# A change to a kernel

A Trainium2 kernel in raw Bass. Each change is traced through the code before it is run; then its result is given, and at the end why.

## The inputs

From the reference program:

~~~python
kernel_name = 'mk_audio_tower_d1_tok_audfeat2048_r4_64c16b'
~~~

The reference program's inputs, by name, type and shape:

~~~text
x: float32 [64, 96, 512]
L0_attn_Wq: float32 [2048, 512]
L0_attn_Wk: float32 [512, 512]
L0_attn_Wv: float32 [512, 512]
L0_attn_Wo: float32 [512, 2048]
L0_attn_qn_w: float32 [128]
L0_attn_kn_w: float32 [128]
L0_ffn_w1: float32 [1408, 512]
L0_ffn_w2: float32 [1408, 512]
L0_ffn_w3: float32 [512, 1408]
~~~

## The kernel

This version passes the check below. Parts that the changes do not touch are left out, as marked.

~~~python
import numpy as np
import concourse.bass as bass
from concourse import mybir
from contextlib import ExitStack
FP32 = mybir.dt.float32
F32R = mybir.dt.float32r
F16 = mybir.dt.float16
I32 = mybir.dt.int32
ALU = mybir.AluOpType
ACT = mybir.ActivationFunctionType
AX = mybir.AxisListType
MAX_OP = bass.bass_isa.ReduceOp.max
ADD_OP = bass.bass_isa.ReduceOp.add
B, CH, T = 64, 32, 512
P = 128
GB = P // CH
NG = B // GB
NT = T // P
STEPS = GB * NT
DMA = 16
START = 1
TOK_SCALE = float(np.float32(1.0 / np.sqrt(np.sqrt(32.0)))) ** 2
D = 512
KD = D // P
HEADS, KV, HD = 16, 4, 128
FF = 1408
Q_AT, K_AT, V_AT, O_AT = 0, KD * HEADS * HD, KD * (HEADS + KV) * HD, KD * (HEADS + 2 * KV) * HD
ATTN_W = O_AT + HEADS * D
FFN_W = 3 * KD * FF
ATTN_PARTS = ((Q_AT, K_AT), (K_AT, V_AT), (V_AT, O_AT), (O_AT, ATTN_W))
A_CHUNK, F_CHUNK = 1024, FF
A_CHUNKS, F_CHUNKS = ATTN_W // A_CHUNK, FFN_W // F_CHUNK
LN_EPS, RMS_EPS, GAMMA_EPS = 1e-5, 1e-6, 1e-8
X_SCALE = 2.0 ** 11
class Weights:
    def __init__(self, sb):
        self.attn = sb("attn_slots", [P, (A_CHUNKS + 1) * A_CHUNK])
        self.ffn = sb("ffn_w", [P, FFN_W], F16)
        self.scale = sb("w_scale", [P, 4])
        self.eps_q, self.eps_k = sb("eps_q", [P, 1]), sb("eps_k", [P, 1])
        self.o_unscale = sb("o_unscale", [P, 1])
        self.halves = self.attn[:, :].bitcast(F16)
    def raw(self, c):
        return self.attn[:, (c + 1) * A_CHUNK:(c + 2) * A_CHUNK]
    def half(self, at, n, low):
        c, off = divmod(at, A_CHUNK)
        start = (2 * c + low) * A_CHUNK + off
        return self.halves[:, start:start + n]
    def hi(self, at, n):
        return self.half(at, n, 0)
    def lo(self, at, n):
        return self.half(at, n, 1)
    def ternary(self, c):
        return self.ffn[:, c * F_CHUNK:(c + 1) * F_CHUNK]
LOOK, MAXIMA_AT = 6, 2
def score_ring():
    order = {}
    for period in range(NG + 1):
        rows = [("row", period, k) for k in range(STEPS)] if period < NG else []
        maxima = [("max", period - 1)] if 1 <= period <= NG else []
# ... lines 61 to 67 stand in the diff
        def pb(name):
            return ctx.enter_context(nc.psum_tensor(name, [P, T], FP32))
        def sem(name):
            return ctx.enter_context(nc.semaphore(name))
        NB, NV, NE, NS = 3, 2, 3 * GB, 3
# ... lines 73 to 81 stand in the diff
        max_parts = sb("max_parts", [P, 2, STEPS], F32R)
        max_t = sb("max_t", [2 * STEPS, P])
# ... lines 84 to 92 stand in the diff
        thr_of, nthr_of = sb("w_thr_of", [P, F_CHUNKS]), sb("w_nthr_of", [P, F_CHUNKS])
        S = [pb(f"score_rows{n}") for n in range(NS)]
# ... lines 95 to 112 stand in the diff
        a_scaled, a_hi, a_lo = sem("w_a_scaled"), sem("w_a_hi"), sem("w_a_lo")
        f_below, f_done = sem("w_f_below"), sem("w_f_done")
        ring = score_ring()
# ... lines 116 to 155 stand in the diff
                for part in range(2):
                    row = QP[g % NB][3 * CH + part:3 * CH + part + 1, :, :].bitcast(FP32)
                    sp.dma_start(row, max_t[part * STEPS:(part + 1) * STEPS, :]).then_inc(max_in, DMA)
            def load_attn(c):
                if c >= NA:
# ... lines 161 to 262 stand in the diff
                for u in range(2, STEPS + 2):
                    if u < STEPS:
                        exps(g, u)
# ... lines 266 to 276 stand in the diff
                n = ring["row", g, k]
                dve.wait_ge(s_full, n + 1)
                nc.vector.reduce_max(row_max[:, g % 2, k:k + 1], S[n % NS][:, :], AX.X).then_inc(s_free, 1)
            def split_maxima(g):
                dve.wait_ge(s_free, ring["row", g, STEPS - 1] + 1)
                if g > 0:
                    dve.wait_ge(s_full, ring["max", g - 1] + 1)
                nc.vector.tensor_scalar(max_parts[:, 0, :], row_max[:, g % 2, :], -1.0, None, ALU.mult
                                        ).then_inc(max_split, 1)
                dve.wait_ge(max_split, 2 * g + 1)
                nc.vector.scalar_tensor_tensor(max_parts[:, 1, :], row_max[:, g % 2, :], -1.0,
                                               max_parts[:, 0, :].bitcast(FP32), ALU.mult, ALU.subtract
                                               ).then_inc(max_split, 1)
            def take_transposed(g):
                n = ring["max", g]
                dve.wait_ge(s_full, n + 1)
                if g > 0:
# ... lines 294 to 330 stand in the diff
                                            ).then_inc(folded, 1)
                steps = [0]
                def link(ins):
                    steps[0] += 1
# ... lines 335 to 341 stand in the diff
                link(nc.vector.tensor_scalar(W.scale[:, :], tmp[:, :], 2.0 ** 10, None, ALU.mult))
                link(nc.vector.tensor_tensor(tmp[:, :], W.scale[:, :], W.scale[:, :], ALU.mult))
                link(nc.vector.tensor_scalar(W.eps_q[:, :], tmp[:, 0:1], HD * RMS_EPS * X_SCALE ** 2, None, ALU.mult))
                link(nc.vector.tensor_scalar(W.eps_k[:, :], tmp[:, 1:2], RMS_EPS * X_SCALE ** 2, None, ALU.mult))
                link(nc.vector.tensor_tensor(tmp[:, 0:1], pow2[:, 2:3], pow2[:, 3:4], ALU.mult))
                link(nc.vector.tensor_scalar(W.o_unscale[:, :], tmp[:, 0:1], 2.0 ** -15, None, ALU.mult))
                for m, (lo, hi) in enumerate(ATTN_PARTS):
                    n = (hi - lo) // A_CHUNK
                    last = nc.vector.tensor_copy(scale_of[:, lo // A_CHUNK:hi // A_CHUNK],
                                                 W.scale[:, m:m + 1].to_broadcast([P, n]))
                link(last)
                link(nc.vector.tensor_scalar(tmp[:, 0:3], fsum_all[:, :], 1.0 / (FF * D), GAMMA_EPS, ALU.mult, ALU.add))
                for m in range(3):
                    of = slice(m * KD, (m + 1) * KD)
                    mean = tmp[:, m:m + 1].to_broadcast([P, KD])
# ... lines 357 to 370 stand in the diff
            for k in range(STEPS):
                maximum(0, k)
            split_maxima(0)
            for k in range(EARLY):
                maximum(1, k)
                if k == TAKE:
                    take_transposed(0)
            for g in range(NG):
                if g == MEASURED:
                    scales()
                if g + 1 < NG:
                    for k in range(EARLY, STEPS):
                        maximum(g + 1, k)
                    split_maxima(g + 1)
                for k in range(EARLY):
                    if g + 2 < NG:
# ... lines 387 to 399 stand in the diff
                if n >= NS:
                    pe.wait_ge(s_free, n - NS + 1)
                return S[n % NS]
# ... lines 403 to 409 stand in the diff
            def transpose_maxima(g):
                pe.wait_ge(max_split, 2 * (g + 1))
                bank = enter_ring(ring["max", g])
                nc.tensor.matmul(bank[0:2 * STEPS, 0:P], max_parts[:, :, :].bitcast(FP32), ident[:, :],
                                 start=True, stop=True).then_inc(s_full, 1)
            def cols(g, u):
                n = STEPS * g + u
                i, b = u // GB, u % GB
                if u == 0:
                    pe.wait_ge(max_in, 2 * DMA * (g + 1))
                if n >= 3:
# ... lines 421 to 440 stand in the diff
                if u >= MAX_AT and g + 2 < NG:
                    rows(g + 2, u - MAX_AT)
                if u == MAX_AT + TAKE and g + 1 < NG:
                    transpose_maxima(g + 1)
                if u < STEPS:
# ... lines 446 to 453 stand in the diff
                rows(0, k)
            for k in range(LOOK):
                rows(1, k)
                if k == TAKE:
                    transpose_maxima(0)
            cols(0, 0)
            cols(0, 1)
# ... lines 461 to 466 stand in the diff
BT = P // SEQ
G = HEADS // KV
KF = FF // P
V_SHIFT = 2.0 ** -16
def blocks(nc, W, h1, tables_in, norm_in, mask_in, ident_in, out):
    with ExitStack() as ctx:
        def sb(name, shape, dt=FP32):
            return ctx.enter_context(nc.sbuf_tensor(name, shape, dt))
        def sem(name):
            return ctx.enter_context(nc.semaphore(name))
        PROJ = [ctx.enter_context(nc.psum_tensor(f"proj{n}", [P, D], FP32)) for n in range(2)]
        TR = [ctx.enter_context(nc.psum_tensor(f"transposed{n}", [P, D], FP32)) for n in range(2)]
        FB = [ctx.enter_context(nc.psum_tensor(f"ffn_sum{n}", [P, D], FP32)) for n in range(BT)]
        SCORES = TR[1]
        ffn_w = W.ffn
# ... lines 482 to 509 left out
        rden = sb("row_sums_inv", [P, HEADS])
# ... lines 511 to 519 left out
        const_in, const_set = sem("b_const_in"), sem("b_const_set")
        ln_in, res_in, out_done = sem("b_ln_in"), sem("b_res_in"), sem("b_out_done")
        ln1_var, ln1_rstd, ln1 = sem("b_ln1_var"), sem("b_ln1_rstd"), sem("b_ln1")
        ln2_var, ln2_rstd, ln2 = sem("b_ln2_var"), sem("b_ln2_rstd"), sem("b_ln2")
        xt, x_hi, x_lo = sem("b_xt"), sem("b_x_hi"), sem("b_x_lo")
        proj, squared, ssum, roped_a, roped_b = (sem("b_proj"), sem("b_squared"), sem("b_ssum"), sem("b_roped_a"),
                                                 sem("b_roped_b"))
        added, mean_sq, rms, q_ready, v_out = (sem("b_added"), sem("b_mean_sq"), sem("b_rms"), sem("b_q_ready"),
                                               sem("b_v_out"))
        qkt, qkt_out = sem("b_qkt"), sem("b_qkt_out")
        scored, masked, sub, exped, probs = (sem("b_scored"), sem("b_masked"), sem("b_sub"), sem("b_exped"),
                                             sem("b_probs"))
        soft = sem("b_soft")
        ln1_self, ln2_self = sem("b_ln1_self"), sem("b_ln2_self")
        taken, pt_out, pv, c_hi, c_lo = sem("b_taken"), sem("b_pt_out"), sem("b_pv"), sem("b_c_hi"), sem("b_c_lo")
        o_sum, h2_done = sem("b_o_sum"), sem("b_h2_done")
        xt2, x2_hi, x2_lo = sem("b_xt2"), sem("b_x2_hi"), sem("b_x2_lo")
        f1, tanhed, gated, hid_hi, hid_lo = (sem("b_f1"), sem("b_tanhed"), sem("b_gated"), sem("b_hid_hi"),
                                             sem("b_hid_lo"))
        w3, o_out = sem("b_w3"), sem("b_o_out")
        NPROJ = 2 + KV
        FG = [range(0, 4), range(4, 8), range(8, KF)]
        NF = len(FG)
# ... lines 543 to 553 left out
        def bcast(ap, shape, at):
            return ap.unsqueeze(at).to_broadcast(shape)
# ... lines 556 to 560 left out
        def _(sp):
            sp.dma_start(h_ln[:, :], h1[0:P, :]).then_inc(ln_in, DMA)
            for dst, src in ((tables[:, :, :], tables_in), (norm_w[:, :, :], norm_in), (mask[:, :], mask_in),
                             (ident[:, :], ident_in)):
                sp.dma_start(dst, src).then_inc(const_in, DMA)
            def body(n, attn, ffn):
                if attn and not (isinstance(n, int) and n + 1 >= NTT):
                    sp.wait_ge(ln1, n + 1)
                    sp.dma_start(h_ln[:, :], h1[bass.ds((n + 1) * P, P), :]).then_inc(ln_in, DMA)
                if attn:
                    sp.wait_ge(h2_done, n)
                    sp.dma_start(h_res[:, :], h1[bass.ds(n * P, P), :]).then_inc(res_in, DMA)
                if ffn:
                    sp.wait_ge(o_out, n + START)
                    sp.dma_start(out[bass.ds((n - 1) * P, P), :], o_tile[:, :]).then_inc(out_done, DMA)
            over_tiles(sp, body)
            sp.wait_ge(out_done, DMA * NTT + START)
        @block.gpsimd
        def _(pool):
# ... lines 580 to 582 left out
            def rope_sum(n, c):
                pool.wait_ge(roped_b, 5 * n + c + 1)
                nc.gpsimd.tensor_tensor(rope[:, c, :], ra[c % 2][:, :], rb[c % 2][:, :], ALU.add).then_inc(added, 1)
                pool.wait_ge(mean_sq, 5 * n + c + 1)
                of = slice(G * c, G * c + G)
                nc.gpsimd.tensor_tensor(rr[:, of], ms[:, of], minus_half[:, 0:G], ALU.pow).then_inc(rms, 1)
# ... lines 589 to 591 left out
                nc.gpsimd.tensor_tensor(view, view, bcast(rr[:, of], [P, G, HD], 2), ALU.mult).then_inc(q_ready, 1)
# ... lines 593 to 595 left out
            def body(n, attn, ffn):
                if not attn:
# ... lines 598 to 606 left out
        def _(act):
            def take_x(n):
                act.wait_ge(xt, n + 1)
                nc.scalar.copy(xh[:, :], TR[0][:, :]).then_inc(x_hi, 1)
# ... lines 611 to 615 left out
            def tanh(n, f):
                w = len(FG[f]) * P
                act.wait_ge(f1, 2 * NF * n + 2 * f + 1)
                act.wait_ge(gated, NF * n + f + START)
                nc.scalar.activation(th[:, 0:w], FB[2 * (f % 2)][:, 0:w], ACT.Tanh, scale=0.5 / X_SCALE
                                     ).then_inc(tanhed, 1)
            def hidden_hi(n, f):
                tiles = FG[f]
                act.wait_ge(gated, NF * n + f + 1 + START)
                nc.scalar.mul(hh[:, tiles[0]:tiles[-1] + 1, :].rearrange("p k t -> p (k t)"),
                              hid[:, 0:len(tiles) * P], 2.0 ** -6).then_inc(hid_hi, 1)
            def take_qk(n, c):
                act.wait_ge(qkt, 5 * n + c + 1)
                src = TR[c % 2][:, :]
                if c == 0:
                    nc.scalar.copy(kT[:, :, :].rearrange("p h t -> p (h t)"), src).then_inc(qkt_out, 1)
                else:
                    nc.scalar.copy(qT[:, c - 1, :].rearrange("p (b g t) -> p g b t", g=G, b=BT),
# ... lines 634 to 636 left out
            def body(n, attn, ffn):
                last = isinstance(n, int) and n + 1 >= NTT
                if attn:
                    for c in range(1, KV):
                        square(n, c)
                if ffn:
                    act.wait_ge(xt2, n)
                    nc.scalar.copy(x2h[:, :], TR[1][:, :]).then_inc(x2_hi, 1)
                if attn:
# ... lines 646 to 648 left out
                for f in range(NF):
                    for m in range(2):
                        if ffn and m == 0:
                            tanh(n - 1, f)
                        if attn:
                            for c in TRANSPOSE_AT.get((f, m), []):
                                take_qk(n, c)
                        if attn and (f, m) == (NF - 1, 1):
                            act.wait_ge(sub, n + 1)
                            nc.scalar.activation(pr[:, :, :], sd[:, :, :], ACT.Exp).then_inc(exped, 1)
                        if ffn and m == 1:
                            hidden_hi(n - 1, f)
                if attn:
                    if not last:
                        take_x(n + 1)
                    act.wait_ge(pv, n + 1)
                    for b in range(BT):
                        nc.scalar.copy(context(ch, b), weighed(b)).then_inc(c_hi, 1)
                    if not last:
# ... lines 668 to 670 left out
        def _(dve):
            for start in (o_out, gated, out_done):
                dve.sem_inc(start, START)
            nc.vector.memset(minus_half[:, :], -0.5).then_inc(const_set, 1)
            def ln_stats(n, m, src, var_done, self_sem):
# ... lines 676 to 680 left out
                nc.vector.tensor_scalar(var[:, m, :], mv[:, m, 1:2], LN_EPS, X_SCALE ** -2, ALU.add, ALU.mult
                                        ).then_inc(var_done, 1)
            def ln_apply(n, m, src, dst, rstd_done, done):
                dve.wait_ge(rstd_done, n + 1)
                nc.vector.tensor_scalar(dst, src, mv[:, m, 0:1], rstd[:, m, :], ALU.subtract, ALU.mult
                                        ).then_inc(done, 1)
            def x_low(n):
                dve.wait_ge(x_hi, n + 1)
                nc.vector.tensor_tensor(xl[:, :], TR[0][:, :], xh[:, :], ALU.subtract).then_inc(x_lo, 1)
            def rotate(n, c):
# ... lines 691 to 698 left out
                nc.vector.tensor_tensor(a, y, bcast(tables[:, w, :], [P, G, HD], 1), ALU.mult).then_inc(roped_a, 1)
                nc.vector.tensor_tensor(b[:, :, 0:half], y[:, :, half:HD],
                                        bcast(tables[:, w + 1, 0:half], [P, G, half], 1), ALU.mult
# ... lines 702 to 705 left out
                nc.vector.tensor_reduce(ss[:, G * c:G * c + G], sq[c % 2][:, :].rearrange("p (h d) -> p h d", d=HD),
                                        AX.X, ALU.add).then_inc(ssum, 1)
                dve.wait_ge(ssum, 5 * n + c + 1)
                of = slice(G * c, G * c + G)
# ... lines 710 to 712 left out
                else:
                    nc.vector.tensor_scalar(ms[:, of], ss[:, of], W.eps_q[:, :], None, ALU.add).then_inc(mean_sq, 1)
            def gate(n, f):
                w = len(FG[f]) * P
                dve.wait_ge(tanhed, NF * n + f + 1)
                dve.wait_ge(f1, 2 * NF * n + 2 * f + 2)
                nc.vector.scalar_tensor_tensor(hid[:, 0:w], th[:, 0:w], 1.0, FB[2 * (f % 2) + 1][:, 0:w],
                                               ALU.add, ALU.mult).then_inc(gated, 1)
            def hidden_lo(n, f):
                tiles = FG[f]
                dve.wait_ge(hid_hi, NF * n + f + 1)
# ... lines 724 to 727 left out
                dve.wait_ge(hid_lo, NF * n + f + 1)
            def context_lo(n, b):
                dve.wait_ge(c_hi, BT * n + b + 1)
                nc.vector.tensor_tensor(context(cl, b), weighed(b), context(ch, b), ALU.subtract).then_inc(c_lo, 1)
            dve.wait_ge(ln_in, DMA)
            ln_stats(0, 0, h_ln[:, :], ln1_var, ln1_self)
            dve.wait_ge(const_in, 4 * DMA)
# ... lines 735 to 740 left out
            def body(n, attn, ffn):
                last = isinstance(n, int) and n + 1 >= NTT
# ... lines 743 to 749 left out
                if ffn:
                    dve.wait_ge(x2_hi, n)
                    nc.vector.tensor_tensor(x2l[:, :], TR[1][:, :], x2h[:, :], ALU.subtract).then_inc(x2_lo, 1)
                if attn:
                    rotate(n, KV)
                    if not last:
                        dve.wait_ge(ln_in, DMA * (n + 2))
# ... lines 757 to 762 left out
                def link(ins):
                    step[0] += 1
                    ins.then_inc(soft, 1)
                    dve.wait_ge(soft, 5 * n + step[0])
# ... lines 767 to 771 left out
                if attn:
# ... lines 773 to 775 left out
                    nc.vector.tensor_tensor(sd[:, :, :], sm[:, :, :], bcast(mx[:, :], [P, HEADS, SEQ], 2),
                                            ALU.subtract).then_inc(sub, 1)
# ... lines 778 to 797 left out
                if ffn:
                    dve.wait_ge(w3, n)
                    dve.wait_ge(out_done, DMA * (n - 1) + START)
                    nc.vector.scalar_tensor_tensor(o_tile[:, :], PROJ[1][:, :], 2.0 ** -6, h2[:, :], ALU.mult, ALU.add
                                                   ).then_inc(o_out, 1)
                if attn:
# ... lines 804 to 810 left out
                    dve.wait_ge(res_in, DMA * (n + 1))
                    nc.vector.scalar_tensor_tensor(h2[:, :], PROJ[1][:, :], W.o_unscale[:, :], h_res[:, :], ALU.mult,
                                                   ALU.add).then_inc(h2_done, 1)
# ... lines 814 to 817 left out
        def _(pe):
            pe.wait_ge(const_in, 4 * DMA)
            def transpose(dst, src, last_sem):
                for k in range(KD):
                    t = nc.tensor.transpose(dst[:, k * P:(k + 1) * P], src[:, k * P:(k + 1) * P], ident[:, :])
                t.then_inc(last_sem, 1)
            def split_products(dst, pairs, done):
# ... lines 825 to 828 left out
                t.then_inc(done, 1)
            def project(n, c):
# ... lines 831 to 844 left out
                for k in range(KD):
                    at = (K_AT + k * KV * HD if c == 0 else V_AT + k * KV * HD if c == NPROJ - 1
# ... lines 847 to 858 left out
            def gate_products(n, f, m):
# ... lines 860 to 864 left out
                if f == 2:
                    pe.wait_ge(gated, NF * n + 1 + START)
                for j, t in enumerate(FG[f]):
                    for k in range(KD):
                        at = (m * KD + k) * FF + t * P
                        w = ffn_w[:, at:at + P]
                        dst = FB[2 * (f % 2) + m][:, j * P:(j + 1) * P]
# ... lines 872 to 889 left out
            def down_products(n, tiles):
# ... lines 891 to 896 left out
                for k in tiles:
                    if k == 0 or k in (FG[1][0], FG[2][0]):
                        f = [g[0] for g in FG].index(k)
                        pe.wait_ge(hid_hi, NF * n + f + 1)
                        pe.wait_ge(hid_lo, NF * n + f + 1)
                    at = 2 * KD * FF + k * D
# ... lines 903 to 907 left out
            def weigh_values(n, ffn):
                pe.wait_ge(v_out, n + 1)
                pe.wait_ge(pt_out, n + 1)
                if ffn:
                    pe.wait_ge(gated, NF * n + START)
                for h in range(KV):
                    for b in range(BT):
                        of = slice(b * SEQ, (b + 1) * SEQ)
# ... lines 916 to 918 left out
            def output_products(n, ffn):
                if ffn:
                    pe.wait_ge(o_out, n + START)
                for k in range(HEADS):
# ... lines 923 to 925 left out
                    at = O_AT + k * D
# ... lines 927 to 934 left out
            def body(n, attn, ffn):
                last = isinstance(n, int) and n + 1 >= NTT
# ... lines 937 to 966 left out
def program(nc, qk, vt, w_attn, w_ffn, tables, norm_w, mask, ident, out):
    h1 = nc.dram_tensor("h1_rows", (TOK, D), FP32, kind="Internal").ap()
    with ExitStack() as ctx:
        W = Weights(lambda name, shape, dt=FP32: ctx.enter_context(nc.sbuf_tensor(name, shape, dt)))
# ... lines 971 to 982 left out
    return rotary.astype(np.float32), mask, np.eye(P, dtype=np.float32)
def _tiled(w):
    return w.reshape(-1, P, w.shape[1]).transpose(1, 0, 2).reshape(P, -1)
def kernel(**inputs):
# ... lines 987 to 991 left out
    qk = a["x"][:, :2 * CH].reshape(NG, GB, 2, CH, T)
# ... lines 993 to 997 left out
        "w_attn": np.concatenate([_tiled(a[f"L0_attn_{n}"].T) for n in ("Wq", "Wk", "Wv", "Wo")], axis=1),
        "w_ffn": np.concatenate([_tiled(a[f"L0_ffn_{n}"].T) for n in ("w1", "w2", "w3")], axis=1),
# ... lines 1000 to 1012 left out
~~~

## The check

Each version is built for the chip and then run in the instruction-level simulator with its race detector on. The run must end, and the outputs must be finite and agree with the reference within bounds. A version can fail by a data race, a semaphore race, a deadlock, NaN or inf, wrong values, a read of memory that it has not written, or a refusal by the build. The simulator fills memory that was never written with NaN and refuses most reads of bytes that still belong to an earlier tile.

## Change 1, to the kernel above

~~~diff
--- before.py
+++ after.py
@@ -61,7 +61,10 @@
         for entry in rows[:MAXIMA_AT] + maxima + rows[MAXIMA_AT:]:
             order[entry] = len(order)
     return order
-def token_attention(nc, qk, vt, h1, ident_in, W, w_attn, w_ffn):
+def shares(counts):
+    ends = [sum(counts[:n + 1]) for n in range(len(counts))]
+    return [range(end - count, end) for count, end in zip(counts, ends)]
+def token_attention(nc, qk_raw, vt, h1, ident_in, W, w_attn, w_ffn):
     with ExitStack() as ctx:
         def sb(name, shape, dt=FP32):
             return ctx.enter_context(nc.sbuf_tensor(name, shape, dt))
@@ -73,9 +76,9 @@
         QP = [sb(f"q_parts{n}", [P, GB, T], F32R) for n in range(NB)]
         KP = [sb(f"k_parts{n}", [P, GB, T], F32R) for n in range(NB)]
         VT = [sb(f"v_t{n}", [P, NT, P]) for n in range(NV)]
-        raw = sb("qk_raw", [P, 2, T])
-        high, low = sb("qk_high", [P, 2, T], F32R), sb("qk_low", [P, 2, T], F32R)
+        qk = sb("qk_split", [P, 4, T])
         E = sb("exps", [P, NE, T])
+        SUM = sb("exp_sums", [P, GB, T])
         ident = sb("tok_ident", [P, P])
         ones = sb("tok_ones", [P, CH])
         row_max = sb("row_max", [P, 2, STEPS])
@@ -84,9 +87,9 @@
         den_t = sb("tok_den_t", [P, STEPS, CH])
         rden = sb("tok_rden", [P, STEPS])
         out = sb("tok_out_sum", [P, T])
-        raw_f = [sb(f"raw_ffn{n}", [P, F_CHUNK]) for n in range(2)]
-        amax, fsum = sb("w_amax", [P, A_CHUNKS]), sb("w_fsum", [P, F_CHUNKS])
-        amax4, amax_all = sb("w_amax4", [P, 4]), sb("w_amax_all", [P, 4])
+        raw_f = sb("raw_ffn", [P, F_CHUNK])
+        bound, fsum = sb("w_bound", [P, A_CHUNKS]), sb("w_fsum", [P, F_CHUNKS])
+        bound4, bound_all = sb("w_bound4", [P, 4]), sb("w_bound_all", [P, 4])
         fsum3, fsum_all = sb("w_fsum3", [P, 3]), sb("w_fsum_all", [P, 3])
         tmp, pow2 = sb("w_tmp", [P, 4]), sb("w_pow2", [P, 4])
         scale_of = sb("w_scale_of", [P, A_CHUNKS])
@@ -95,18 +98,21 @@
         ST = [pb(f"score_cols{n}") for n in range(3)]
         OUT = pb("tok_out")
         DEN = pb("tok_den")
-        NA = 8
+        NA, NF = 8, 6
         ident_in_sem = sem("t_ident_in")
         const_set = sem("t_const_set")
-        qk_in, stacked = sem("t_qk_in"), sem("t_stacked")
+        qk_in = [sem(f"t_qk_in{n}") for n in range(2)]
+        stacked = [sem(f"t_stacked{n}") for n in range(2)]
         v_in = [sem(f"t_v_in{n}") for n in range(NV)]
         hi_done, lo_done = sem("t_hi_done"), sem("t_lo_done")
         s_full, s_free, max_split = sem("t_s_full"), sem("t_s_free"), sem("t_max_split")
         max_in = sem("t_max_in")
-        st_done, exp_done, pv_done = sem("t_st_done"), sem("t_exp_done"), sem("t_pv_done")
+        st_done, exp_done = sem("t_st_done"), sem("t_exp_done")
+        summed, out_done, den_done = sem("t_summed"), sem("t_out_done"), sem("t_den_done")
         den_turned, inverted, inverse_out = sem("t_den_turned"), sem("t_inverted"), sem("t_inverse_out")
         h_done, h_out = sem("t_h_done"), sem("t_h_out")
         a_in = [sem(f"w_a_in{n}") for n in range(NA)]
+        fm_in = [sem(f"w_fm_in{n}") for n in range(NF)]
         f_in = [sem(f"w_f_in{n}") for n in range(2)]
         a_stat, f_stat = sem("w_a_stat"), sem("w_f_stat")
         folded, reduced, chain = sem("w_folded"), sem("w_reduced"), sem("w_chain")
@@ -116,40 +122,66 @@
         COPIES = 6 * DMA
         MAX_AT = 2 + STEPS - LOOK
         TAKE = 1
-        VALUES_AT = [7, 9, 10, 11, 13, 15, 16, 17]
-        SPLIT_AT = 14
         EARLY = 14
-        MEASURE_AT, CONVERT_AT = [12, 16], [11, 16]
-        MEASURED = 6
+        MEASURED = 8
         SCALED = 14
-        A_MEASURED = [range(4 * g, 4 * g + 4) if g < A_CHUNKS // 4 else () for g in range(NG)]
-        F_MEASURED = [range(2 * g, 2 * g + 2) if g < MEASURED else () for g in range(NG)]
-        A_CONVERTED = [range(2 * (g - MEASURED), 2 * (g - MEASURED) + 2) if g >= MEASURED else () for g in range(NG)]
-        F_CONVERTED = [()] * MEASURED + [(0,), (1,), (2,), (3,), (4,), (5,), (6, 7), (8, 9), (10,), (11,)]
+        SPLIT_AT = 13
+        A_MEASURE_AT, F_MEASURE_AT, CONVERT_AT = (3, 8, 12), (5, 15), (3, 12, 16)
+        A_MEASURED = shares([2, 3] * 4 + [0] * 8)
+        F_MEASURED = shares([2, 1] * 4 + [0] * 8)
+        A_CONVERTED = shares([0] * 8 + [2, 2, 2, 2, 3, 3, 3, 3])
+        F_CONVERTED = shares([0] * 8 + [1] * 6 + [3, 3])
+        BEFORE_TAIL = 6
+        DEPTH = [2] * 8 + [1] * 5 + [2] * 3
+        SUMS_BEFORE = [sum(GB * d for d in DEPTH[:g]) for g in range(NG + 1)]
+        DENS_BEFORE = [sum(NT - d for d in DEPTH[:g]) for g in range(NG + 1)]
+        OUT_AT = {8: 0, 10: 1, 13: 2, 17: 3}
+        DEN_AT = {1: {12: None, 15: 2, 18: 3}, 2: {15: None, 18: 3}}
         block = ctx.enter_context(nc.Block())
+        def staged(g):
+            return E[:, NE - 4:NE, :] if g == 1 else qk[:, :, :]
+        def split_raw(g):
+            return staged(g)[:, 0:2, :]
+        def split_high(g):
+            return staged(g)[:, 2:4, :].bitcast(F32R)
+        def split_low(g):
+            return staged(g)[:, 0:2, :].bitcast(F32R)
+        def copies(g):
+            return COPIES * (g // 2 + 1)
+        def ffn_stage(c):
+            return W.ffn[:, :].bitcast(FP32)[:, (c % NF) * F_CHUNK:(c % NF + 1) * F_CHUNK]
+        def ffn_raw(c):
+            in_tail = c >= BEFORE_TAIL and (c - BEFORE_TAIL) % 2 == 0
+            return qk[:, :, :].rearrange("p s t -> p (s t)")[:, 0:F_CHUNK] if in_tail else raw_f[:, :]
+        def ffn_raw_in(c):
+            if c < BEFORE_TAIL:
+                return f_in[0], DMA * (c + 1)
+            t = c - BEFORE_TAIL
+            return (f_in[1], DMA * (t // 2 + 1)) if t % 2 == 0 else (f_in[0], DMA * (BEFORE_TAIL + t // 2 + 1))
         @block.sync
         def _(sp):
             def load_qk(g):
-                if g > 0:
-                    sp.wait_ge(lo_done, g)
-                sp.dma_start(raw[:, :, :], qk[g, :, :, :]).then_inc(qk_in, DMA)
+                if g == 2:
+                    sp.wait_ge(stacked[0], copies(0))
+                elif g > 2:
+                    sp.wait_ge(stacked[(g - 1) % 2], copies(g - 1))
+                sp.dma_start(split_raw(g), qk_raw[g, :, :, :]).then_inc(qk_in[g % 2], DMA)
             def stack(g):
-                p = g % NB
+                p, done = g % NB, stacked[g % 2]
                 if g >= NB:
                     sp.wait_ge(st_done, STEPS * (g - NB + 1))
                 sp.wait_ge(hi_done, g + 1)
-                for dst, which in ((QP[p], 0), (KP[p], 1)):
-                    for r in (0, 1 if which == 0 else 2):
-                        sp.dma_start(dst[r:3 * CH:3, :, :].bitcast(FP32), high[:, which, :].bitcast(FP32)
-                                     ).then_inc(stacked, DMA)
+                high, low = split_high(g).bitcast(FP32), split_low(g).bitcast(FP32)
+                sp.dma_start(QP[p][0:3 * CH:3, :, :].bitcast(FP32), high[:, 0, :]).then_inc(done, DMA)
+                sp.dma_start(KP[p][0:3 * CH:3, :, :].bitcast(FP32), high[:, 1, :]).then_inc(done, DMA)
+                sp.dma_start(QP[p][1:3 * CH:3, :, :].bitcast(FP32), high[:, 0, :]).then_inc(done, DMA)
+                sp.dma_start(KP[p][2:3 * CH:3, :, :].bitcast(FP32), high[:, 1, :]).then_inc(done, DMA)
                 sp.wait_ge(lo_done, g + 1)
-                sp.dma_start(QP[p][2:3 * CH:3, :, :].bitcast(FP32), low[:, 0, :].bitcast(FP32)
-                             ).then_inc(stacked, DMA)
-                sp.dma_start(KP[p][1:3 * CH:3, :, :].bitcast(FP32), low[:, 1, :].bitcast(FP32)
-                             ).then_inc(stacked, DMA)
+                sp.dma_start(QP[p][2:3 * CH:3, :, :].bitcast(FP32), low[:, 0, :]).then_inc(done, DMA)
+                sp.dma_start(KP[p][1:3 * CH:3, :, :].bitcast(FP32), low[:, 1, :]).then_inc(done, DMA)
             def load_v(g):
                 if g >= NV:
-                    sp.wait_ge(pv_done, NT * (g - NV + 1))
+                    sp.wait_ge(out_done, NT * (g - NV + 1))
                 sp.dma_start(VT[g % NV][:, :, :].rearrange("p i n -> p (i n)"), vt[g, :, :]).then_inc(v_in[g % NV], DMA)
             def store_max(g):
                 sp.wait_ge(s_free, ring["max", g] + 1)
@@ -161,102 +193,145 @@
                     sp.wait_ge(a_stat, c - NA + 1)
                 sp.dma_start(W.raw(c), w_attn[:, c * A_CHUNK:(c + 1) * A_CHUNK]).then_inc(a_in[c % NA], DMA)
             def measure_ffn(c):
-                if c >= 2:
-                    sp.wait_ge(f_stat, c - 1)
-                sp.dma_start(raw_f[c % 2][:, :], w_ffn[:, c * F_CHUNK:(c + 1) * F_CHUNK]).then_inc(f_in[c % 2], DMA)
+                if c >= NF:
+                    sp.wait_ge(f_stat, c - NF + 1)
+                sp.dma_start(ffn_stage(c), w_ffn[:, c * F_CHUNK:(c + 1) * F_CHUNK]).then_inc(fm_in[c % NF], DMA)
             def convert_ffn(c):
-                if c < 2:
-                    sp.wait_ge(f_stat, F_CHUNKS)
-                else:
+                if c == BEFORE_TAIL:
+                    sp.wait_ge(stacked[(NG - 1) % 2], copies(NG - 1))
+                elif c == BEFORE_TAIL + 1:
+                    sp.wait_ge(f_done, BEFORE_TAIL)
+                elif c > BEFORE_TAIL:
                     sp.wait_ge(f_done, c - 1)
-                sp.dma_start(raw_f[c % 2][:, :], w_ffn[:, c * F_CHUNK:(c + 1) * F_CHUNK]).then_inc(f_in[c % 2], DMA)
+                elif c > 0:
+                    sp.wait_ge(f_done, c)
+                sp.dma_start(ffn_raw(c), w_ffn[:, c * F_CHUNK:(c + 1) * F_CHUNK]).then_inc(ffn_raw_in(c)[0], DMA)
             def store_h(g):
                 sp.wait_ge(h_done, g + 1)
                 sp.dma_start(h1[g * P:(g + 1) * P, :], out[:, :]).then_inc(h_out, DMA)
             load_qk(0)
+            load_qk(1)
             sp.dma_start(ident[:, :], ident_in).then_inc(ident_in_sem, DMA)
+            stack(0)
+            load_qk(2)
+            stack(1)
             load_v(0)
-            stack(0)
-            load_qk(1)
             load_v(1)
-            stack(1)
-            load_qk(2)
+            for c in A_MEASURED[0]:
+                load_attn(c)
+            for c in F_MEASURED[0]:
+                measure_ffn(c)
             store_max(0)
             for g in range(NG):
                 if g + 2 < NG:
                     stack(g + 2)
+                if 0 < g and g + 1 < NG:
+                    load_v(g + 1)
+                for c in A_MEASURED[g + 1] if g + 1 < NG else ():
+                    load_attn(c)
+                for c in F_MEASURED[g + 1] if g + 1 < NG else ():
+                    measure_ffn(c)
+                early = F_CONVERTED[g] if g < NG - 2 else F_CONVERTED[g][:2] if g == NG - 2 else ()
+                for c in early:
+                    convert_ffn(c)
                 if g + 3 < NG:
                     load_qk(g + 3)
-                if 0 < g and g + 1 < NG:
-                    load_v(g + 1)
-                for c in F_MEASURED[g]:
-                    measure_ffn(c)
-                for c in F_CONVERTED[g]:
-                    convert_ffn(c)
-                for c in A_MEASURED[g]:
-                    load_attn(c)
                 if g > 0:
                     store_h(g - 1)
                 if g + 1 < NG:
                     store_max(g + 1)
+                for c in F_CONVERTED[g][len(early):]:
+                    convert_ffn(c)
             store_h(NG - 1)
             sp.wait_ge(h_out, NG * DMA)
         @block.gpsimd
         def _(pool):
-            def split_low(g):
+            def lower(g):
                 pool.wait_ge(hi_done, g + 1)
-                nc.gpsimd.tensor_tensor(low[:, :, :], raw[:, :, :], high[:, :, :].bitcast(FP32), ALU.subtract
+                nc.gpsimd.tensor_tensor(split_low(g), split_raw(g), split_high(g).bitcast(FP32), ALU.subtract
                                         ).then_inc(lo_done, 1)
-            def scale_attn(c):
-                pool.wait_ge(chain, SCALED)
-                nc.gpsimd.tensor_scalar(W.raw(c), W.raw(c), scale_of[:, c:c + 1], None, ALU.mult).then_inc(a_scaled, 1)
+            def sum_pair(g, b):
+                pool.wait_ge(exp_done, STEPS * g + GB + b + 1)
+                if g > 0 and b == 0:
+                    pool.wait_ge(den_done, DENS_BEFORE[g - 1] + 1)
+                first = (STEPS * g + b) % NE
+                second = (STEPS * g + GB + b) % NE
+                nc.gpsimd.tensor_tensor(SUM[:, b, :], E[:, first, :], E[:, second, :], ALU.add).then_inc(summed, 1)
+            def sum_third(g, b):
+                pool.wait_ge(exp_done, STEPS * g + 2 * GB + b + 1)
+                pool.wait_ge(summed, SUMS_BEFORE[g] + b + 1)
+                third = (STEPS * g + 2 * GB + b) % NE
+                nc.gpsimd.tensor_tensor(SUM[:, b, :], SUM[:, b, :], E[:, third, :], ALU.add).then_inc(summed, 1)
             def attn_low(c):
                 pool.wait_ge(a_hi, c + 1)
+                pool.wait_ge(a_scaled, c + 1)
                 nc.gpsimd.tensor_tensor(W.lo(c * A_CHUNK, A_CHUNK), W.raw(c), W.hi(c * A_CHUNK, A_CHUNK), ALU.subtract
                                         ).then_inc(a_lo, 1)
             def reduce_partitions():
                 pool.wait_ge(folded, 4 + 3)
-                nc.gpsimd.partition_all_reduce(amax_all[:, :], amax4[:, :], P, MAX_OP).then_inc(reduced, 1)
+                nc.gpsimd.partition_all_reduce(bound_all[:, :], bound4[:, :], P, MAX_OP).then_inc(reduced, 1)
                 pool.wait_ge(reduced, 1)
                 nc.gpsimd.partition_all_reduce(fsum_all[:, :], fsum3[:, :], P, ADD_OP).then_inc(reduced, 1)
                 pool.wait_ge(reduced, 2)
             for g in range(3):
-                split_low(g)
+                lower(g)
             for g in range(NG):
                 if g == MEASURED:
                     reduce_partitions()
-                for c in A_CONVERTED[g]:
-                    scale_attn(c)
                 for c in A_CONVERTED[g][:1]:
                     attn_low(c)
+                for b in range(GB):
+                    sum_pair(g, b)
+                if DEPTH[g] == 2:
+                    for b in range(GB):
+                        sum_third(g, b)
+                for c in A_CONVERTED[g][1:2]:
+                    attn_low(c)
                 if g + 3 < NG:
-                    split_low(g + 3)
-                for c in A_CONVERTED[g][1:]:
+                    lower(g + 3)
+                for c in A_CONVERTED[g][2:]:
                     attn_low(c)
         @block.scalar
         def _(act):
-            def split_high(g):
-                act.wait_ge(qk_in, DMA * (g + 1))
-                if g > 0:
-                    act.wait_ge(stacked, COPIES * g)
-                nc.scalar.copy(high[:, :, :], raw[:, :, :]).then_inc(hi_done, 1)
+            def raise_(g):
+                act.wait_ge(qk_in[g % 2], DMA * (g // 2 + 1))
+                if g == 2:
+                    act.wait_ge(stacked[0], copies(0))
+                elif g > 2:
+                    act.wait_ge(stacked[(g - 1) % 2], copies(g - 1))
+                nc.scalar.copy(split_high(g), split_raw(g)).then_inc(hi_done, 1)
             def exps(g, u):
-                act.wait_ge(st_done, STEPS * g + u + 1)
-                if u % GB == 0 and NT * g + u // GB >= 3:
-                    act.wait_ge(pv_done, NT * g + u // GB - 2)
-                nc.scalar.activation(E[:, (STEPS * g + u) % NE, :], ST[(STEPS * g + u) % 3][:, :], ACT.Exp,
-                                     scale=TOK_SCALE).then_inc(exp_done, 1)
-            def measure_ffn(c):
-                act.wait_ge(f_in[c % 2], DMA * (c // 2 + 1))
-                nc.scalar.activation(W.ternary(c), raw_f[c % 2][:, :], ACT.Abs, accum_out=fsum[:, c:c + 1]
+                n = STEPS * g + u
+                act.wait_ge(st_done, n + 1)
+                if n >= NE:
+                    was, i = divmod(n - NE, STEPS)
+                    i, b = divmod(i, GB)
+                    if b == 0:
+                        act.wait_ge(out_done, NT * was + i + 1)
+                    if i <= DEPTH[was]:
+                        act.wait_ge(summed, SUMS_BEFORE[was] + GB * max(i - 1, 0) + b + 1)
+                    elif b == 0:
+                        act.wait_ge(den_done, DENS_BEFORE[was] + i - DEPTH[was] + 1)
+                if n == NE - 4:
+                    act.wait_ge(stacked[1], copies(1))
+                nc.scalar.activation(E[:, n % NE, :], ST[n % 3][:, :], ACT.Exp, scale=TOK_SCALE).then_inc(exp_done, 1)
+            def bound_attn(c):
+                act.wait_ge(a_in[c % NA], DMA * (c // NA + 1))
+                nc.scalar.activation(W.attn[:, 0:A_CHUNK], W.raw(c), ACT.Abs, accum_out=bound[:, c:c + 1]
+                                     ).then_inc(a_stat, 1)
+            def sum_ffn(c):
+                act.wait_ge(fm_in[c % NF], DMA * (c // NF + 1))
+                nc.scalar.activation(ffn_stage(c), ffn_stage(c), ACT.Abs, accum_out=fsum[:, c:c + 1]
                                      ).then_inc(f_stat, 1)
             def attn_high(c):
-                act.wait_ge(a_scaled, c + 1)
+                act.wait_ge(chain, SCALED)
                 if c > 0:
                     act.wait_ge(a_lo, c)
-                nc.scalar.copy(W.hi(c * A_CHUNK, A_CHUNK), W.raw(c)).then_inc(a_hi, 1)
+                scale = scale_of[:, c:c + 1]
+                nc.scalar.activation(W.hi(c * A_CHUNK, A_CHUNK), W.raw(c), ACT.Copy, scale=scale).then_inc(a_hi, 1)
+                nc.scalar.activation(W.raw(c), W.raw(c), ACT.Copy, scale=scale).then_inc(a_scaled, 1)
             for g in range(3):
-                split_high(g)
+                raise_(g)
             exps(0, 0)
             exps(0, 1)
             for g in range(NG):
@@ -266,11 +341,12 @@
                     elif g + 1 < NG:
                         exps(g + 1, u - STEPS)
                     if u == SPLIT_AT and g + 3 < NG:
-                        split_high(g + 3)
-                    if u in MEASURE_AT and F_MEASURED[g]:
-                        measure_ffn(F_MEASURED[g][MEASURE_AT.index(u)])
-                    if u in CONVERT_AT and A_CONVERTED[g]:
-                        attn_high(A_CONVERTED[g][CONVERT_AT.index(u)])
+                        raise_(g + 3)
+                    for at, chunks, what in ((A_MEASURE_AT, A_MEASURED[g], bound_attn),
+                                             (F_MEASURE_AT, F_MEASURED[g], sum_ffn),
+                                             (CONVERT_AT, A_CONVERTED[g], attn_high)):
+                        if u in at and at.index(u) < len(chunks):
+                            what(chunks[at.index(u)])
         @block.vector
         def _(dve):
             def maximum(g, k):
@@ -294,37 +370,35 @@
                     dve.wait_ge(max_in, 2 * DMA * g)
                 nc.vector.tensor_copy(max_t[:, :], S[n % NS][0:2 * STEPS, 0:P]).then_inc(s_free, 1)
             def turn_sums(g):
-                dve.wait_ge(pv_done, NT * (g + 1))
+                dve.wait_ge(den_done, DENS_BEFORE[g + 1])
                 nc.vector.transpose(den_t[:, :, :].rearrange("p k c -> p (k c)"), DEN[:, :]).then_inc(den_turned, 1)
             def invert(g):
                 dve.wait_ge(den_turned, g + 1)
                 nc.vector.reciprocal(rden[:, :], den_t[:, :, 0]).then_inc(inverted, 1)
                 dve.wait_ge(inverted, g + 1)
-                nc.vector.transpose(den_t[:, :, :].rearrange("p k c -> p (k c)"), rden[:, :].unsqueeze(2).to_broadcast([P, STEPS, CH])
-                                    ).then_inc(inverse_out, 1)
+                nc.vector.transpose(den_t[:, :, :].rearrange("p k c -> p (k c)"),
+                                    rden[:, :].unsqueeze(2).to_broadcast([P, STEPS, CH])).then_inc(inverse_out, 1)
             def finish(g):
                 dve.wait_ge(inverse_out, g + 1)
+                dve.wait_ge(out_done, NT * (g + 1))
                 if g > 0:
                     dve.wait_ge(h_out, DMA * g)
-                nc.vector.tensor_tensor(out[:, :], OUT[:, :],
-                                        den_t[:, :, :].rearrange("p k c -> p (k c)"), ALU.mult).then_inc(h_done, 1)
-            def largest(c):
-                dve.wait_ge(a_in[c % NA], DMA * (c // NA + 1))
-                nc.vector.tensor_reduce(amax[:, c:c + 1], W.raw(c), AX.X, ALU.max, apply_absolute_value=True
-                                        ).then_inc(a_stat, 1)
+                nc.vector.tensor_tensor(out[:, :], OUT[:, :], den_t[:, :, :].rearrange("p k c -> p (k c)"), ALU.mult
+                                        ).then_inc(h_done, 1)
             def below(c):
-                dve.wait_ge(f_in[c % 2], DMA * (F_CHUNKS // 2 + c // 2 + 1))
-                nc.vector.tensor_scalar(W.ternary(c), raw_f[c % 2][:, :], nthr_of[:, c:c + 1], None, ALU.is_lt
+                done, count = ffn_raw_in(c)
+                dve.wait_ge(done, count)
+                nc.vector.tensor_scalar(W.ternary(c), ffn_raw(c), nthr_of[:, c:c + 1], None, ALU.is_lt
                                         ).then_inc(f_below, 1)
             def above(c):
                 dve.wait_ge(f_below, c + 1)
-                nc.vector.scalar_tensor_tensor(W.ternary(c), raw_f[c % 2][:, :], thr_of[:, c:c + 1], W.ternary(c),
+                nc.vector.scalar_tensor_tensor(W.ternary(c), ffn_raw(c), thr_of[:, c:c + 1], W.ternary(c),
                                                ALU.is_gt, ALU.subtract).then_inc(f_done, 1)
             def scales():
                 dve.wait_ge(a_stat, A_CHUNKS)
                 dve.wait_ge(f_stat, F_CHUNKS)
                 for m, (lo, hi) in enumerate(ATTN_PARTS):
-                    nc.vector.tensor_reduce(amax4[:, m:m + 1], amax[:, lo // A_CHUNK:hi // A_CHUNK], AX.X, ALU.max
+                    nc.vector.tensor_reduce(bound4[:, m:m + 1], bound[:, lo // A_CHUNK:hi // A_CHUNK], AX.X, ALU.max
                                             ).then_inc(folded, 1)
                 for m in range(3):
                     nc.vector.tensor_reduce(fsum3[:, m:m + 1], fsum[:, m * KD:(m + 1) * KD], AX.X, ALU.add
@@ -335,7 +409,7 @@
                     ins.then_inc(chain, 1)
                     dve.wait_ge(chain, steps[0])
                 dve.wait_ge(reduced, 2)
-                link(nc.vector.tensor_scalar(tmp[:, :], amax_all[:, :], 1e-30, None, ALU.max))
+                link(nc.vector.tensor_scalar(tmp[:, :], bound_all[:, :], 1e-30, None, ALU.max))
                 link(nc.vector.tensor_scalar(pow2[:, :].bitcast(I32), tmp[:, :].bitcast(I32), 0x7f800000, None,
                                              ALU.bitwise_and))
                 link(nc.vector.reciprocal(tmp[:, :], pow2[:, :]))
@@ -357,14 +431,6 @@
                     link(nc.vector.tensor_scalar(thr_of[:, of], mean, 0.5, None, ALU.mult))
                     last = nc.vector.tensor_scalar(nthr_of[:, of], mean, -0.5, None, ALU.mult)
                 link(last)
-            def weights(g, k):
-                if k in (1, 5, 9, 13) and A_MEASURED[g]:
-                    largest(A_MEASURED[g][k // 4])
-                for n, c in enumerate(F_CONVERTED[g]):
-                    if k == (3, 10)[n]:
-                        below(c)
-                    if k == (5, 12)[n]:
-                        above(c)
             nc.vector.memset(ones[:, :], 1.0).then_inc(const_set, 1)
             for n in range(NB):
                 nc.vector.memset(KP[n][3 * CH:3 * CH + 2, :, :].bitcast(FP32), 1.0).then_inc(const_set, 1)
@@ -387,13 +453,22 @@
                         maximum(g + 2, k)
                     if k == TAKE and g + 1 < NG:
                         take_transposed(g + 1)
-                    weights(g, k)
-                    if k == 7:
+                    for c in F_CONVERTED[g] if k == 3 and g < NG - 2 else ():
+                        below(c)
+                    for c in F_CONVERTED[g] if k == 5 and g < NG - 2 else ():
+                        above(c)
+                    for c in F_CONVERTED[g][:2] if k == 5 and g == NG - 2 else ():
+                        below(c)
+                        above(c)
+                    if k == 8:
                         turn_sums(g)
-                    if k == 8:
+                    if k == 9:
                         invert(g)
-                    if k == 9:
+                    if k == 10:
                         finish(g)
+                for c in F_CONVERTED[g][2:] if g == NG - 2 else F_CONVERTED[g] if g == NG - 1 else ():
+                    below(c)
+                    above(c)
         @block.tensor
         def _(pe):
             def enter_ring(n):
@@ -403,7 +478,7 @@
             def rows(g, k):
                 b, t = k // NT, k % NT
                 if k == 0:
-                    pe.wait_ge(stacked, COPIES * (g + 1))
+                    pe.wait_ge(stacked[g % 2], copies(g))
                 bank = enter_ring(ring["row", g, k])
                 nc.tensor.matmul(bank[:, :], QP[g % NB][0:3 * CH, b, t * P:(t + 1) * P], KP[g % NB][0:3 * CH, b, :],
                                  start=True, stop=True).then_inc(s_full, 1)
@@ -421,20 +496,28 @@
                     pe.wait_ge(exp_done, n - 2)
                 nc.tensor.matmul(ST[n % 3][:, :], KP[g % NB][0:3 * CH + 2, b, i * P:(i + 1) * P],
                                  QP[g % NB][0:3 * CH + 2, b, :], start=True, stop=True).then_inc(st_done, 1)
-            def values(g, i, sums):
-                if i == 0 and sums and g > 0:
-                    pe.wait_ge(den_turned, g)
-                if i == 0 and not sums:
+            def weigh(g, i):
+                if i == 0:
                     if g > 0:
                         pe.wait_ge(h_done, g)
                     pe.wait_ge(v_in[g % NV], DMA * (g // NV + 1))
                 pe.wait_ge(exp_done, STEPS * g + GB * (i + 1))
                 for b in range(GB):
-                    into, by = (DEN, ones[:, :]) if sums else (OUT, VT[g % NV][:, i, b * CH:(b + 1) * CH])
-                    last = nc.tensor.matmul(into[b * CH:(b + 1) * CH, :], by, E[:, (STEPS * g + GB * i + b) % NE, :],
-                                            start=(i == 0), stop=(i == NT - 1))
-                if sums:
-                    last.then_inc(pv_done, 1)
+                    last = nc.tensor.matmul(OUT[b * CH:(b + 1) * CH, :], VT[g % NV][:, i, b * CH:(b + 1) * CH],
+                                            E[:, (STEPS * g + GB * i + b) % NE, :], start=(i == 0), stop=(i == NT - 1))
+                last.then_inc(out_done, 1)
+            def total(g, i):
+                if i is None:
+                    if g > 0:
+                        pe.wait_ge(den_turned, g)
+                    pe.wait_ge(summed, SUMS_BEFORE[g + 1])
+                else:
+                    pe.wait_ge(exp_done, STEPS * g + GB * (i + 1))
+                for b in range(GB):
+                    of = SUM[:, b, :] if i is None else E[:, (STEPS * g + GB * i + b) % NE, :]
+                    last = nc.tensor.matmul(DEN[b * CH:(b + 1) * CH, :], ones[:, :], of, start=(i is None),
+                                            stop=(i == NT - 1))
+                last.then_inc(den_done, 1)
             def step(g, u):
                 if u < MAX_AT and g + 1 < NG:
                     rows(g + 1, u - 2 + LOOK)
@@ -446,8 +529,12 @@
                     cols(g, u)
                 elif g + 1 < NG:
                     cols(g + 1, u - STEPS)
-                if u in VALUES_AT:
-                    values(g, *divmod(VALUES_AT.index(u), 2))
+                if u in OUT_AT:
+                    weigh(g, OUT_AT[u])
+                if u in DEN_AT[DEPTH[g]]:
+                    total(g, DEN_AT[DEPTH[g]][u])
+                if g > 0 and u + STEPS in DEN_AT[DEPTH[g - 1]]:
+                    total(g - 1, DEN_AT[DEPTH[g - 1]][u + STEPS])
             pe.wait_ge(ident_in_sem, DMA)
             pe.wait_ge(const_set, 1 + NB)
             for k in range(STEPS):
@@ -461,6 +548,7 @@
             for g in range(NG):
                 for u in range(2, STEPS + 2):
                     step(g, u)
+            total(NG - 1, NT - 1)
 TOK = 64 * 32
 NTT = TOK // P
 SEQ = 32
~~~

### Trace

1. Hunks in order.
   - `shares` is new, and the parameter becomes `qk_raw`.
   - `raw/high/low` become `qk` [P,4,T]. `SUM` is added, `raw_f` becomes single, and amax becomes `bound`.
   - `qk_in` and `stacked` split by parity. `pv_done` becomes `out_done`/`den_done`; `summed` and `fm_in[6]` are added.
   - New schedules and helpers appear: group 1 is staged in E slots 8..11, ffn staging goes into `W.ffn`, and tail chunks go into `qk`.
   - SP's loads and stacks are reordered.
   - Pool gains `sum_pair`/`sum_third` and loses scaling. ACT gains `bound_attn`, `sum_ffn` and a scaling `attn_high`.
   - DVE loses `largest`, and its turn/invert/finish move to k=8,9,10. PE's `values` splits into `weigh` and `total`.

2. Space. Per partition, qk falls 12288→8192, SUM adds 8192, and raw_f falls 11264→5632. The net is −1536 B. PSUM stays at 3+3+1+1=8 banks. `ffn_stage` needs 6·1408=8448 fp32, exactly 16896 fp16. A tail chunk of 1408 fits in qk's 2048.

3. Can group 1's staging meet the exps? E has 12 slots, and n=8 is the first exp into slot 8. `if n == NE - 4: act.wait_ge(stacked[1], copies(1))` waits for 96, all six copies, and `stack(1)` itself waited on `hi_done` 2 and `lo_done` 2. Slots 9..11 follow on ACT. This holds.

4. The qk buffer. Load 2 waits `stacked[0]`≥96; load 3 waits `stacked[0]`≥192 (group 2); load 15 waits `stacked[0]`≥768 (group 14). `lower` writes low over raw after `hi_done`, and the high copy has then already read raw. Each element is read and written by one instruction.

5. Can increments of groups g and g+2 mix on `stacked`? From g=2 on, load g+1 needs stack g complete. For 1 against 3, `stack(3)` needs `hi_done` 4. `raise_(3)` sits at u=13, after exps(0,8) has waited for `stacked[1]`≥96. For 0 against 2, load 2 waits. `qk_in` is likewise closed, since each stack waits on `hi_done` of its own group.

6. E reuse. For n=12: was=0, i=0, b=0, so `out_done`≥1 and `summed`≥1. For n=20 (i=2, depth 2): `out_done`≥3 and `summed`≥4+0+1=5, which is sum_third. For n=24 (i=3): `den_done`≥0+3−2+1=2, which is the direct total. For a depth-1 group, i=2 gives base+2 and i=3 gives base+3, matching the order None,2,3. Later b's of a block follow on ACT after the b=0 wait, and `summed` is waited per b.

7. SUM and DEN. `sum_pair(g,0)` waits `DENS_BEFORE[g-1] + 1`, the None total of g−1, which is SUM's last reader. `sum_third` waits for its own pair. The None total waits all `SUMS_BEFORE[g+1]` and `den_turned` g. Its four matmuls go to four different quadrants with start=True, so no start clears another's bits. The direct ones accumulate, and the last is at u=2 of the next group. Group 15 gets `total(NG - 1, NT - 1)` after the loop. `turn_sums` waits the full count.

8. Does the PE/DVE order deadlock? Turn(g−1) at k=8 needs maximum(g+1,8), whose rows run at step(g,4), and den total(g−1,3) at step(g,2). Finish(g−1) at k=10 needs rows(g+1,10) at step(g,6). `weigh(g,0)` at u=8 waits `h_done` g afterwards, and total None is at 12 or 15. exps(g,12) needs weigh(g,0) at u=8, while cols lead exps by at most three; exps(g+1,0) needs u=10, exps(g+1,4) needs u=13 or 15, exps(g+1,8) needs u=17 and step(g+1,2). No cycle.

9. Measurement. Attn counts 2,3 four times give 20; ffn 2,1 four times give 12, all through g=7. Reloading `fm_in` slot c−6 waits `f_stat` c−5, and attn waits `a_stat` c−7. DVE's `scales()` at g=8 waits 20 and 12. ACT reaches them by u=12 of group 7, with rows(9,0..) already taken by DVE in iteration 7. Pool waits `folded` 7 after finishing its group-7 sums. exps(8,12) is the first ACT work needing Pool's group-8 sums; attn_low(0) before them needs only ACT u=3 and `chain` 14. This closes.

10. attn conversion. hi(c)/lo(c) occupy slot c and raw(c) slot c+1. `attn_high(c)` waits `a_lo` c, so raw(c−1) has been read. Slot 0 is the Abs dump, written before `chain` 14, since DVE waited `a_stat` 20. `attn_low` waits both `a_hi` and `a_scaled`. The in-place scale follows the hi read on ACT's strict FIFO at the same addresses; the Trainium skill documents stale same-engine read-after-write, but here neither ACT instruction reads the other's result. Repeated dump writes to slot 0 are read by nobody. How strictly the detector treats that pair is not printed and remains a small risk. Pool's order (first, sums, second, lower, third) fits ACT's u=3,12,13,16.

11. Does `bound`, a sum and not a maximum, alter values? Each |w| is at most its own chunk sum, so fp16 cannot overflow. The scale is still a power of two. `eps_q`, `eps_k` and `o_unscale` derive from the same `pow2`, so it cancels. Typical scaled weights drop from about 2^8 to about 1. lo is then near 2^-12 with fp16 steps of about 2^-22, so the hi+lo pair still carries about 23 bits. V shrinks likewise to order 1 after `V_SHIFT`. The power of two makes ACT's scaled value exact, so hi and the later subtraction agree.

12. ffn conversion. Chunks 0..5 each go in raw_f after `f_done` c. Chunk 6 goes in qk after `stacked[1]`≥768. Chunk 7 waits 6, 8 waits 7, 9 waits 8, 10 waits 9, 11 waits 10, each freeing its buffer two chunks back. `f_in[0]` gives 16..96, then 112, 128, 144 for 7,9,11; `f_in[1]` gives 16,32,48 for 6,8,10. The formula for c=11 is t=5: 16·(6+2+1)=144, in agreement. Ternary writes come after all `f_stat`, so staging bytes are free.

13. Tail order. In SP iteration 14, convert 8 follows store_max(15) and waits for chunk 6, done by DVE at k=5. In iteration 15, store_h(14) precedes chunks 9..11, and DVE's finish(15) needs only that store. Convert 11 waits for chunk 9, which DVE runs after its loop. store_h(15) is last. No cycle.

14. `out_done` now guards V: `load_v(g)` waits NT·(g−1), all weighs of g−2. `finish` waits `out_done` as well. Removed `pv_done` waits are all matched. The omitted call site is taken as positional and cannot be checked.

15. No printed line yields a fault. The riskiest new access is group 1's q/k staging in E slots 8..11, closed by the `stacked[1]` wait at n == NE − 4. Next is ACT's back-to-back read and overwrite of raw(c), resting on FIFO order. The forecast is a pass.

Verdict before the run: it passes the check (chance of passing: 82 in 100).

### Result

The version deadlocked.

~~~text
DeadlockException: Deadlock detected!
simulate(): machine quiescent with 19 timeline(s) still parked — deadlock:
  core 0 I-1274: parked on SemWait { wait: SyncWait { sync_type: semaphore, id: 144, ant_name: Some("w_chain"), wait_mode: sem_ge_imm, wait_value: Some(14), wait_reg: None }, receive_overhead_ns: 8 }
  core 0 I-2199: parked on SemWait { wait: SyncWait { sync_type: semaphore, id: 110, ant_name: Some("t_s_full"), wait_mode: sem_ge_imm, wait_value: Some(166), wait_reg: None }, receive_overhead_ns: 7 }
  core 0 I-284: parked on SemWait { wait: SyncWait { sync_type: semaphore, id: 111, ant_name: Some("t_s_free"), wait_mode: sem_ge_imm, wait_value: Some(172), wait_reg: None }, receive_overhead_ns: 0 }
  core 0 I-3516: parked on SemWait { wait: SyncWait { sync_type: semaphore, id: 115, ant_name: Some("t_exp_done"), wait_mode: sem_ge_imm, wait_value: Some(133), wait_reg: None }, receive_overhead_ns: 29 }
[cut]
~~~

## Trying a fix

`w_chain` 14 is ACT in `attn_high(0)`, group 8, u=3, after `exps(8,3)`. `t_s_full` 166 is DVE: ring entry 165 is row (9,12), taken by `maximum(9,12)` inside iteration 7, before `scales()`. PE issues that row at `step(8,8)`, but `cols(8,7)` waits `t_exp_done` 133, thus `exps(8,4)`, queued behind `attn_high(0)`. That closes the cycle. `t_s_free` 172 is SP's `store_max(9)`, a follower; the rest is cut. The 3 in `CONVERT_AT` set it off. DVE must first reach row (9,13), issued at `step(8,9)` after `cols(8,8)`, which needs `exps(8,5)`; so the first conversion must come at u=5 or later. Position 8 leaves margin, still precedes `exps(8,12)`, which needs Pool's sums after `attn_low(0)`, and spares the DVE order. The later positions 12 and 16 are clear.

~~~diff
--- before.py
+++ after.py
@@ -127,5 +127,5 @@
         SCALED = 14
         SPLIT_AT = 13
-        A_MEASURE_AT, F_MEASURE_AT, CONVERT_AT = (3, 8, 12), (5, 15), (3, 12, 16)
+        A_MEASURE_AT, F_MEASURE_AT, CONVERT_AT = (3, 8, 12), (5, 15), (8, 12, 16)
         A_MEASURED = shares([2, 3] * 4 + [0] * 8)
         F_MEASURED = shares([2, 1] * 4 + [0] * 8)
~~~

With `exps(8,8)` issued before `attn_high(0)`, PE passes `step(8,9)`, DVE ends iteration 7 and runs `scales()`, and `chain` reaches 14. Pool's `attn_low(0)` then precedes its group-8 sums, still ahead of `exps(8,12)`. Counts and space stay as they were. The remaining risk lies in what the deadlock hid: the in-place scaling by ACT, the tail conversions in `qk`, and the accuracy of the scales taken from sums. Chance of passing: 84 in 100.

The patched version passed the check.

The run confirms the cure: the semaphore waits can all be met, and the in-place scaling, the tail conversions and the scales from sums passed too. It was not run on a chip. The patch gives up the early place of the first conversion, u=3, in all of groups 8 to 15. By the same count `EARLY` at 12 would also break the cycle, since row (9,11) is issued before `cols(8,7)`; that was not run.

## Why change 1 failed

An in-order engine that waits holds back everything queued behind it, so the engine that raises `chain` must not still need work that hangs on ACT's later exps. `scales()` comes only after DVE's iteration before it. Before the change, conversions began in group 6 at u=11, after `exps(6,11)`, so row (7,13), issued at step(6,9), was not held back.

A chip would hang too, since the same semaphore waits are unsatisfiable there (not run).

The trace in hindsight. Step 9 went wrong. It said ACT reaches the counts "with rows(9,0..) already taken by DVE in iteration 7" and never asked how far those rows run: `EARLY = 14` carries them to (9,13). It also called `exps(8,12)` the first ACT work that needs Pool's group-8 sums and then wrote "This closes". But ACT had to pass the `chain` wait at u=3 first, and Pool was itself held in `reduce_partitions()`.

Step 8 had the right offset: row (g+1,8) at step(g,4) and (g+1,10) at step(g,6). It applied this only to turn and finish, and closed with "No cycle". Carried on to k=12 and k=13 and set beside `pe.wait_ge(exp_done, n - 2)` and ACT's wait, it gives the cycle. Step 10 set the Pool order against ACT's u=3, 12, 13 and 16 but not against DVE's position. Step 15 then said that no printed line yields a fault, although the printed lines hold the whole cycle.

To carry over. When a schedule change moves the first consumer of a value to an earlier step, or its producer to a later one, work out what the producing engine must still finish before it makes that value. Then check that none of it needs output which the waiting engine would issue after its wait, directly or through a third engine.
